# A change to a kernel

A Trainium2 kernel in Tile for eight cores. Each change is traced through the code before it is run; then its result is given, and at the end why.

## The inputs

From the reference program:

~~~python
kernel_name = 'mk_seq_preln_d1_jaxref_r8_a9350a'
~~~

The reference program's inputs, by name, type and shape, before any split over the cores:

~~~text
L0_attn_x: bfloat16 [1, 2048, 128]
L0_attn_Wq: bfloat16 [128, 1024]
L0_attn_bq: bfloat16 [1024]
L0_attn_Wk: bfloat16 [128, 1024]
L0_attn_bk: bfloat16 [1024]
L0_attn_Wv: bfloat16 [128, 1024]
L0_attn_bv: bfloat16 [1024]
L0_attn_Wo: bfloat16 [1024, 128]
L0_attn_bo: bfloat16 [128]
L0_ffn_gate_w: bfloat16 [128, 8]
L0_ffn_w1: bfloat16 [8, 128, 512]
L0_ffn_b1: bfloat16 [8, 512]
L0_ffn_w2: bfloat16 [8, 512, 128]
L0_ffn_b2: bfloat16 [8, 128]
~~~

## The kernel

This version passes the check below.

~~~python
import math
import ml_dtypes
import numpy as np
from concourse import mybir
import concourse.bass as bass
ACT = mybir.ActivationFunctionType
OP = mybir.AluOpType
BF = mybir.dt.bfloat16
F32 = mybir.dt.float32
U32 = mybir.dt.uint32
ENG = mybir.EngineType
GROUPS = [list(range(8))]
ALL = ("core_a", "core_b", "hbm")
def input_shard_spec():
    return {
        "L0_attn_x": (None, ALL, None),
        "L0_ffn_w1": (ALL, None, None),
        "L0_ffn_b1": (ALL, None),
    }
def _tables():
    a = np.arange(2048, dtype=np.float64) * (math.pi / 4096.0)
    cos, tan = np.cos(a), np.tan(a)
    col = np.zeros((8, 128, 6), np.float32)
    row = np.zeros((8, 128, 512), ml_dtypes.bfloat16)
    for r in range(8):
        for t in range(2):
            s = slice(r * 256 + t * 128, r * 256 + t * 128 + 128)
            col[r, :, t] = cos[s]
            col[r, :, 2 + t] = tan[s]
            col[r, :, 4 + t] = 1e-6 / cos[s]
            ratio = 1.0 + tan[s][:, None] * tan[s][None, :]
            row[r, :, 256 + 128 * t:384 + 128 * t] = np.triu(ratio).astype(ml_dtypes.bfloat16)
        row[r, :, 0:256] = tan[r * 256:r * 256 + 256].astype(ml_dtypes.bfloat16)[None, :]
    eye = np.eye(128, dtype=np.float32)
    fold = np.zeros((128, 256), np.float32)
    fold[:, 0:128] = eye - 1.0 / 128.0
    fold[0, 128:256] = 1.0 / 128.0
    return col, row, eye.astype(ml_dtypes.bfloat16), fold.astype(ml_dtypes.bfloat16), eye
def kernel(tc, ins, outs):
    nc = tc.nc
    out = outs[0]
    col_np, row_np, id_np, fold_np, eye_np = _tables()
    col_d = nc.inline_tensor(col_np, name="tab_col")
    row_d = nc.inline_tensor(row_np, name="tab_row")
    id_d = nc.inline_tensor(id_np, name="tab_id")
    fold_d = nc.inline_tensor(fold_np, name="tab_fold")
    eye_d = nc.inline_tensor(eye_np, name="tab_eye")
    order = {ENG.PE, ENG.Activation, ENG.DVE, ENG.Pool, ENG.SP}
    with tc.sbuf_pool(name="sb", bufs=1) as sb, tc.sbuf_pool(name="rot", bufs=4) as rot, \
            tc.psum_pool(name="ps", bufs=1) as psp, tc.manual_schedule(engines=order):
        A0, A1, B0, B1, C0, C1, W0, W1 = range(8)
        gen = [0]
        def bank(b, dtype=F32, shape=None):
            gen[0] += 1
            shape = shape or [128, 1024 if dtype == BF else 512]
            return psp.tile(shape, dtype, name=f"ps{gen[0]}", offset=2048 * b)
        def tl(shape, dtype, name):
            return sb.tile(shape, dtype, name=name)
        def mm(o, lhsT, rhs, start):
            return nc.tensor.matmul(o, lhsT=lhsT, rhs=rhs, start=start, stop=True, skip_group_check=True)
        rc = tl([128, 8, 130], BF, "rc")
        pr_sb = tl([128, 8, 130], BF, "pr_sb")
        w1a = tl([128, 8, 512], BF, "w1a")
        every = [tl([32, 8, 4, 128], BF, f"every{t}") for t in range(2)]
        bkv = tl([128, 512], BF, "bkv")
        nc.gpsimd.memset(bkv[:].bitcast(U32), 0)
        wz = tl([128, 512], BF, "wz")
        nc.vector.memset(wz[:].bitcast(U32), 0)
        mhalf = tl([128, 1], F32, "mhalf")
        nc.vector.memset(mhalf[:], -0.5)
        vcs = [tl([128, 16, 130], BF, f"vcs{t}") for t in range(2)]
        for t in range(2):
            nc.vector.memset(vcs[t][:, :, 64:65], 1.0)
        bp = tl([128, 768], BF, "bp")
        nc.gpsimd.memset(bp[:].bitcast(U32), 0)
        bqp, b1p, b2p = bp[:, 0:128], bp[:, 128:640], bp[:, 640:768]
        pf = tl([128, 8, 130], BF, "pf")
        nc.gpsimd.memset(pf[:, 0, :].bitcast(U32), 0)
        combT = [tl([128, 128], BF, f"combT{t}") for t in range(2)]
        for t in range(2):
            nc.gpsimd.memset(combT[t][:].bitcast(U32), 0)
        def load(eng, shape, dtype, name, src, dst=None):
            t = tl(shape, dtype, name) if dst is None else None
            eng.dma_start(out=t[:] if dst is None else dst, in_=src)
            return t
        x_sb = load(nc.sync, [128, 2, 128], BF, "x_sb", ins["L0_attn_x"][0].rearrange("(t p) d -> p t d", p=128))
        wk = load(nc.scalar, [128, 1024], BF, "wk", ins["L0_attn_Wk"][:, :])
        ident = load(nc.sync, [128, 128], BF, "ident", id_d[:, :])
        load(nc.sync, None, None, None, ins["L0_attn_bk"].ap().rearrange("(a b) -> a b", a=2), bkv[0:2, :])
        wv = load(nc.sync, [128, 1024], BF, "wv", ins["L0_attn_Wv"][:, :])
        pid = nc.scalar.partition_id()
        col = load(nc.scalar, [128, 6], F32, "col", col_d[bass.ds(pid, 1), :, :].squeeze(0))
        bvb = load(nc.sync, [128, 1024], BF, "bvb", ins["L0_attn_bv"][:].unsqueeze(0).broadcast_to((128, 1024)))
        wq = load(nc.sync, [128, 1024], BF, "wq", ins["L0_attn_Wq"][:, :])
        load(nc.sync, None, None, None, ins["L0_attn_bq"].ap().rearrange("(a b) -> a b", a=8), bqp[0:8, :])
        w1o = load(nc.sync, [128, 512], BF, "w1o", ins["L0_ffn_w1"][0])
        load(nc.sync, None, None, None, ins["L0_ffn_b1"][:, :], b1p[0:1, :])
        fold = load(nc.sync, [128, 256], BF, "fold", fold_d[:, :])
        bob = load(nc.sync, [128, 128], BF, "bob", ins["L0_attn_bo"][:].unsqueeze(0).broadcast_to((128, 128)))
        gwb = load(nc.sync, [128, 8], BF, "gwb", ins["L0_ffn_gate_w"][:, :])
        eye = load(nc.sync, [128, 128], F32, "eye", eye_d[:, :])
        load(nc.sync, None, None, None, ins["L0_ffn_b2"][:, :], b2p[0:8, :])
        wo = load(nc.sync, [128, 8, 128], BF, "wo", ins["L0_attn_Wo"].ap().rearrange("(c p) d -> p c d", c=8))
        w2 = tl([128, 8, 4, 128], BF, "w2")
        def load_w2(q):
            s = slice(4 * q, 4 * q + 4)
            nc.sync.dma_start(out=w2[:, s, :, :], in_=ins["L0_ffn_w2"][s].rearrange("e (p c) d -> p e c d", c=4))
        warm = tl([128, 1], F32, "warm")
        nc.scalar.activation(warm[:], mhalf[:], ACT.Gelu)
        row = load(nc.scalar, [128, 512], BF, "row", row_d[bass.ds(pid, 1), :, :].squeeze(0))
        def sel(r, n=128):
            return ident[:, r:r + 1].broadcast_to((128, n))
        dummy = bank(C1)
        for i in range(8):
            mm(dummy[:], wz[:, 0:128], wz[:], True)
        def keep_warm(b, n):
            d = bank(b)
            for i in range(n):
                mm(d[:, 0:256], wz[:, 0:128], wz[:, 0:256], True)
        cc_ctx = tc.collective(replica_groups=GROUPS, sems=5,
                               shared_outs=[rc[:], pr_sb[:], w1a[:], every[0][:], every[1][:]])
        with cc_ctx as cc:
            sem_rc, sem_pr, sem_w1, sem_o0, sem_o1 = cc.sems
            xn = tl([128, 2, 128], BF, "xn")
            xnT = tl([128, 256], BF, "xnT")
            stt = tl([128, 2, 2, 6], F32, "stt")
            mv = tl([128, 2, 2, 2], F32, "mv")
            rs = tl([128, 2, 2], F32, "rs")
            def ln_stats(src, k, t):
                nc.vector.bn_stats(out=stt[:, k, t, :], in_=src)
                nc.vector.bn_aggr(out=mv[:, k, t, :], in_=stt[:, k, t, :])
                nc.vector.tensor_scalar(out=rs[:, k, t:t + 1], in0=mv[:, k, t, 1:2], scalar1=1e-5, scalar2=None, op0=OP.add)
                nc.gpsimd.tensor_tensor(out=rs[:, k, t:t + 1], in0=rs[:, k, t:t + 1], in1=mhalf[:], op=OP.pow)
            def ln_apply(dst, src, k, t):
                nc.vector.tensor_scalar(out=dst, in0=src, scalar1=mv[:, k, t, 0:1], scalar2=rs[:, k, t:t + 1],
                                        op0=OP.subtract, op1=OP.mult)
            for t in range(2):
                ln_stats(x_sb[:, t, :], 0, t)
            kvp = {}
            kvb = {(0, 0, 0): A0, (0, 0, 1): A1, (0, 1, 0): B0, (0, 1, 1): B1,
                   (1, 0, 0): C0, (1, 0, 1): C1, (1, 1, 0): W0, (1, 1, 1): W1}
            def kv_bias(t, kv, h):
                kvp[t, kv, h] = bank(kvb[t, kv, h])
                if kv == 0:
                    mm(kvp[t, kv, h][:], sel(h), bkv[:], True)
            kp = [tl([128, 1024], BF, f"kp{t}") for t in range(2)]
            def vcopy(o, i):
                nc.vector.tensor_copy(out=o, in_=i)
            def kv_mm(t, kv, h):
                ps = kvp[t, kv, h]
                s = slice(512 * h, 512 * h + 512)
                mm(ps[:], xnT[:, 128 * t:128 * t + 128], (wk, wv)[kv][:, s], kv == 1)
                if kv == 0:
                    nc.scalar.activation(kp[t][:, s], ps[:], ACT.Relu, scale=col[:, t:t + 1])
                else:
                    nc.vector.tensor_tensor(out=vcs[t][:, 8 * h:8 * h + 8, 0:64], in0=ps[:].rearrange("p (h d) -> p h d", d=64),
                                            in1=bvb[:, s].rearrange("p (h d) -> p h d", d=64), op=OP.add)
            def v_tan(t, hs=slice(0, 16)):
                nc.vector.tensor_scalar(out=vcs[t][:, hs, 65:130], in0=vcs[t][:, hs, 0:65], scalar1=col[:, 2 + t:3 + t],
                                        scalar2=None, op0=OP.mult)
            def x_tr(t):
                xt = bank((W0, W1)[t], BF)
                nc.tensor.transpose(xt[:, 0:128], xn[:, t, :], ident[:])
                (nc.scalar.copy if t else vcopy)(xnT[:, 128 * t:128 * t + 128], xt[:, 0:128])
            ln_apply(xn[:, 0, :], x_sb[:, 0, :], 0, 0)
            x_tr(0)
            kv_bias(0, 0, 0)
            ln_apply(xn[:, 1, :], x_sb[:, 1, :], 0, 1)
            kv_bias(0, 1, 0)
            kv_mm(0, 1, 0)
            x_tr(1)
            kv_mm(0, 0, 0)
            for t, kv, h in ((0, 1, 1), (0, 0, 1), (1, 1, 0), (1, 0, 0), (1, 1, 1), (1, 0, 1)):
                kv_bias(t, kv, h)
                kv_mm(t, kv, h)
            for h, n in ((0, 8), (8, 4)):
                nc.gpsimd.tensor_tensor(out=vcs[0][:, h:h + n, 65:130], in0=vcs[0][:, h:h + n, 0:65],
                                        in1=col[:, 2:3].unsqueeze(2).broadcast_to((128, n, 65)), op=OP.mult)
            v_tan(1, slice(0, 8))
            v_tan(0, slice(12, 16))
            v_tan(1, slice(8, 16))
            qT = tl([128, 8, 256], BF, "qT")
            qt = tl([128, 8, 256], BF, "qt")
            kT = [tl([128, 8, 128], BF, f"kT{t}") for t in range(2)]
            def q_bias(g, ps):
                mm(ps[:], bqp, ident[:, 2 * g:2 * g + 2].unsqueeze(2).broadcast_to((128, 2, 256)), True)
            bqc = tl([128, 8], F32, "bqc")
            def bq_tr(ps):
                nc.tensor.transpose(ps[:, 0:128], bqp, ident[:])
                nc.scalar.copy(bqc[:], ps[:, 0:8])
            def q_mm(g, ps, first=False):
                for i in range(2):
                    pr = 2 * g + i
                    mm(ps[:, 256 * i:256 * i + 256], wq[:, 128 * pr:128 * pr + 128], xnT[:], first and i == 0)
            def q_act(g, ps):
                nc.scalar.activation(qT[:, 2 * g:2 * g + 2, :], ps[:].rearrange("p (a b) -> p a b", a=2), ACT.Relu)
            def q_pair(pr, ps, dve=False):
                i = ps[:, 256 * (pr % 2):256 * (pr % 2) + 256]
                if dve:
                    nc.vector.tensor_scalar(out=qT[:, pr, :], in0=i, scalar1=bqc[:, pr:pr + 1], scalar2=0.0,
                                            op0=OP.add, op1=OP.max)
                else:
                    nc.scalar.activation(qT[:, pr, :], i, ACT.Relu, bias=bqc[:, pr:pr + 1])
            def q_tan(eng, g):
                s = slice(2 * g, 2 * g + 2)
                eng.tensor_tensor(out=qt[:, s, :], in0=qT[:, s, :],
                                        in1=row[:, 0:256].unsqueeze(1).broadcast_to((128, 2, 256)), op=OP.mult)
            def k_tr(t, ps):
                for pr in range(8):
                    nc.tensor.transpose(ps[:, 128 * pr:128 * pr + 128], kp[t][:, 128 * pr:128 * pr + 128], ident[:])
            def k_copy(t, ps):
                nc.vector.tensor_copy(out=kT[t][:], in_=ps[:].rearrange("p (a b) -> p a b", a=8))
            st_all = tl([128, 8, 130], BF, "st_all")
            st_0 = tl([128, 8, 130], BF, "st_0")
            def st_mm(t, prs, ps, first):
                for i, pr in enumerate(prs):
                    for par in range(2):
                        h = 2 * pr + par
                        mm(ps[64 * par:64 * par + 64, i * 130:i * 130 + 130], kp[t][:, 64 * h:64 * h + 64],
                           vcs[t][:, h, :], first and i == 0)
            def st_copy(dst, prs, ps, copy):
                n = len(prs)
                copy(dst[:, prs[0]:prs[0] + n, :], ps[:, 0:130 * n].rearrange("p (a f) -> p a f", f=130))
            quarter = [range(2 * g, 2 * g + 2) for g in range(4)]
            third = [range(0, 3), range(3, 6), range(6, 8)]
            sbank = [bank(B0), bank(B1), bank(W0), bank(W1)]
            qb = [bank(A0)]
            for t, gs in ((0, (0, 1, 2)), (None, ()), (1, (0, 1)), (0, (3,)), (1, (2, 3))):
                for g in gs:
                    st_mm(t, quarter[g], sbank[g], t == 0)
                if t == 1:
                    for g in gs:
                        st_copy(st_all, quarter[g], sbank[g], nc.scalar.copy if g % 2 else vcopy)
                if t is None:
                    bq_tr(bank(A1, BF))
                    q_mm(0, qb[0], True)
                    q_pair(0, qb[0])
            q_pair(1, qb[0])
            q_tan(nc.gpsimd, 0)
            inc_rc = cc.remote_dma_broadcast_einops(rc[:], st_all[:], remote_sem=sem_rc, rearrange="R p S f -> S p R f")
            cc.wait_inc(sem_rc, inc_rc, acquire=[rc[:]])
            nc.vector.memset(w2[0:1, 0:4, 0, 0:1], 0.0)
            load_w2(0)
            qb += [bank(A1), bank(C1), bank(A0)]
            q_mm(1, qb[1], True)
            for pr in (2, 3):
                q_pair(pr, qb[1], True)
            q_tan(nc.gpsimd, 1)
            q_bias(2, qb[2])
            q_mm(2, qb[2])
            q_act(2, qb[2])
            q_tan(nc.gpsimd, 2)
            ktb = bank(C0, BF)
            k_tr(0, ktb)
            k_copy(0, ktb)
            q_bias(3, qb[3])
            q_mm(3, qb[3])
            q_act(3, qb[3])
            q_tan(nc.gpsimd, 3)
            w1f = tl([128, 512], BF, "w1f")
            o_t, o_8 = [None, None], [None, None]
            def o_slot(t, pr, par):
                if pr < 7:
                    return (0, par), o_t[t][:, par, 65 * pr:65 * pr + 65]
                return (1, par), o_8[t][:, par, 0:65]
            def o_bank7(t):
                o_8[t] = bank((C0, A0)[t], F32, [128, 2, 512])
            def o_banks(t):
                o_t[t] = bank((A0, B0)[t], F32, [128, 2, 512])
            row_mask = [row[:, 256 + 128 * t:384 + 128 * t] for t in range(2)]
            sms = {}
            def sc_mm(t, quad, ps):
                for i in range(4):
                    pr = 4 * quad + i
                    for par in range(2):
                        r = slice(64 * par, 64 * par + 64)
                        mm(ps[par][:, 128 * i:128 * i + 128], kT[t][r, pr, :], qT[r, pr, 128 * t:128 * t + 128], True)
            raws = {}
            def sc_raw(t, quad, ps, pars=(0, 1)):
                for par in pars:
                    raw = raws[t, quad, par] = rot.tile([128, 4, 128], BF, name="sraw")
                    nc.scalar.copy(raw[:], ps[par][:].rearrange("p (a b) -> p a b", a=4))
            def sc_half(t, quad, par, b):
                ps = bank(b)
                r = slice(64 * par, 64 * par + 64)
                for i in range(4):
                    pr = 4 * quad + i
                    mm(ps[:, 128 * i:128 * i + 128], kT[t][r, pr, :], qT[r, pr, 128 * t:128 * t + 128], True)
                return ps
            def sc_mul(t, quad, pool=(), pars=(0, 1)):
                for par in pars:
                    sm = sms[t, quad, par] = rot.tile([128, 4, 128], BF, name="smask")
                    (nc.gpsimd if par in pool else nc.vector).tensor_tensor(
                        out=sm[:], in0=raws[t, quad, par][:], in1=row_mask[t].unsqueeze(1).broadcast_to((128, 4, 128)),
                        op=OP.mult)
            def sc_direct(t, quad, par, ps):
                sm = sms[t, quad, par] = rot.tile([128, 4, 128], BF, name="smask")
                nc.vector.tensor_tensor(out=sm[:], in0=ps[:].rearrange("p (a b) -> p a b", a=4),
                                        in1=row_mask[t].unsqueeze(1).broadcast_to((128, 4, 128)), op=OP.mult)
            def sc_mask(t, quad, ps, pool=(), pars=(0, 1)):
                for par in pars:
                    sc_raw(t, quad, ps, (par,))
                    sc_mul(t, quad, pool, (par,))
            started = set()
            def o_mm(t, pr, par, lhsT, rhs):
                b, o = o_slot(t, pr, par)
                mm(o, lhsT, rhs, (t, b) not in started)
                started.add((t, b))
            def intra(t, prs):
                for pr in prs:
                    quad, i = divmod(pr, 4)
                    for par in range(2):
                        o_mm(t, pr, par, sms[t, quad, par][:, i, :], vcs[t][:, 2 * pr + par, 0:65])
            def inter(t, st, prs):
                ts = slice(128 * t, 128 * t + 128)
                for pr in prs:
                    for qq, f in ((qT, 0), (qt, 65)):
                        for par in range(2):
                            r = slice(64 * par, 64 * par + 64)
                            o_mm(t, pr, par, qq[r, pr, ts], st[r, pr, f:f + 65])
            sc0 = [bank(W0), bank(W1)]
            sc_mm(0, 0, sc0)
            sc_raw(0, 0, sc0)
            sc1 = [bank(B0), bank(B1)]
            sc_mm(0, 1, sc1)
            nc.vector.tensor_tensor(out=rc[:, 1:6:2, :], in0=rc[:, 0:5:2, :], in1=rc[:, 1:6:2, :], op=OP.add)
            nc.vector.tensor_tensor(out=pf[:, 3:5, :], in0=rc[:, 1:2, :].broadcast_to((128, 2, 130)), in1=rc[:, 2:4, :], op=OP.add)
            nc.vector.tensor_tensor(out=rc[:, 6, :], in0=rc[:, 5, :], in1=rc[:, 6, :], op=OP.add)
            nc.vector.tensor_copy(out=pf[:, 1:3, :], in_=rc[:, 0:2, :])
            nc.vector.tensor_tensor(out=pf[:, 5:8, :], in0=pf[:, 4:5, :].broadcast_to((128, 3, 130)), in1=rc[:, 4:7, :], op=OP.add)
            nc.vector.memset(w2[0:1, 4:8, 0, 0:1], 0.0)
            load_w2(1)
            inc_pr = cc.remote_dma_broadcast_einops(pr_sb[:], pf[:], remote_sem=sem_pr, rearrange="R p S f -> S p R f")
            cc.wait_inc(sem_pr, inc_pr, acquire=[pr_sb[:]])
            sc_raw(0, 1, sc1)
            ktb = bank(W0, BF)
            k_tr(1, ktb)
            sc_mul(0, 0)
            sc_mul(0, 1)
            k_copy(1, ktb)
            fb = bank(C1)
            mm(fb[:], fold[:, 0:128], w1o[:], True)
            mm(fb[:], fold[:, 128:256], b1p, False)
            nc.scalar.copy(w1f[:], fb[:])
            inc_w1 = cc.remote_dma_broadcast_einops(w1a[:], w1f[:], remote_sem=sem_w1, repeat="R p f -> S p R f")
            cc.wait_inc(sem_w1, inc_w1, acquire=[w1a[:]])
            o_banks(0)
            o_bank7(0)
            stb = [bank(W1), bank(B0), bank(B1)]
            for g in range(3):
                st_mm(0, third[g], stb[g], True)
            for g in range(3):
                st_copy(st_0, third[g], stb[g], nc.scalar.copy)
            intra(0, range(4))
            inter(0, pr_sb, range(8))
            intra(0, range(4, 8))
            sc10 = [sc_half(1, 0, 0, W0), sc_half(1, 0, 1, W1)]
            sc_raw(1, 0, sc10, (0,))
            sc_mul(1, 0, (0,), (0,))
            o_banks(1)
            gw = tl([128, 8], F32, "gw")
            nc.gpsimd.tensor_copy(out=gw[:], in_=gwb[:])
            o_sb = [tl([128, 16, 64], BF, f"o_sb{t}") for t in range(2)]
            den = [tl([128, 16], F32, f"den{t}") for t in range(2)]
            def n_den(t):
                d = den[t][:].rearrange("p (b a) -> p b a", b=2)[:, :, 0:7]
                o = o_t[t][:, :, 0:455].rearrange("p b (a f) -> p b a f", f=65)[:, :, :, 64]
                nc.vector.tensor_scalar(out=d, in0=o, scalar1=col[:, 4 + t:5 + t], scalar2=None, op0=OP.max)
                nc.vector.reciprocal(d, d)
            def n_den7(t):
                d = den[t][:, 7::8]
                nc.vector.tensor_scalar(out=d, in0=o_8[t][:, :, 64], scalar1=col[:, 4 + t:5 + t], scalar2=None, op0=OP.max)
                nc.vector.reciprocal(d, d)
            def n_part(t, a, b):
                o = o_t[t][:, :, 0:455].rearrange("p b (a f) -> p b a f", f=65)
                d = den[t][:].rearrange("p (b a) -> p b a", b=2)
                nc.vector.tensor_tensor(out=o_sb[t][:, 2 * a:2 * b, :].rearrange("p (a b) d -> p b a d", b=2),
                                        in0=o[:, :, a:b, 0:64],
                                        in1=d[:, :, a:b].unsqueeze(3).broadcast_to((128, 2, b - a, 64)), op=OP.mult)
            def n_last(t):
                nc.vector.tensor_tensor(out=o_sb[t][:, 14:16, :], in0=o_8[t][:, :, 0:64],
                                        in1=den[t][:, 7::8].unsqueeze(2).broadcast_to((128, 2, 64)), op=OP.mult)
            oT = [tl([128, 8, 128], BF, f"oT{t}") for t in range(2)]
            x2 = tl([128, 2, 128], F32, "x2")
            pb = {}
            def tr_o(t, hf):
                of = o_sb[t][:].rearrange("p h d -> p (h d)")
                pb[t, hf] = bank(((W0, A0), (A0, B0))[t][hf], BF)
                for i in range(4):
                    c = 4 * hf + i
                    nc.tensor.transpose(pb[t, hf][:, 128 * i:128 * i + 128], of[:, 128 * c:128 * c + 128], ident[:])
            def cp_o(t, hf):
                (vcopy if hf else nc.scalar.copy)(oT[t][:, 4 * hf:4 * hf + 4, :],
                                                  pb[t, hf][:, 0:512].rearrange("p (a b) -> p a b", a=4))
            yp = {}
            def resid(t):
                yp[t] = bank((C0, A1)[t])
                mm(yp[t][:, 0:128], ident[:], x_sb[:, t, :], True)
                mm(yp[t][:, 0:128], ident[:], bob[:], False)
            def wo_mm(t, hf):
                for c in range(4 * hf, 4 * hf + 4):
                    mm(yp[t][:, 0:128], oT[t][:, c, :], wo[:, c, :], False)
            xn2 = tl([128, 2, 128], F32, "xn2")
            xnT2f = tl([128, 256], F32, "xnT2f")
            xnT2 = tl([128, 256], BF, "xnT2")
            top = tl([128, 2, 8], F32, "top")
            df = tl([128, 2, 4], F32, "df")
            comb = tl([128, 2, 8], F32, "comb")
            m12 = tl([128, 2, 2, 8], F32, "m12")
            lg = {}
            def ln2_a(t):
                ln_stats(yp[t][:, 0:128], 1, t)
            def ln2_b(t):
                ln_apply(xn2[:, t, :], yp[t][:, 0:128], 1, t)
            def ln2_c(t):
                ts = slice(128 * t, 128 * t + 128)
                tp = bank((C1, B1)[t])
                nc.tensor.transpose(tp[:, 0:128], xn2[:, t, :], eye[:])
                nc.scalar.activation(xnT2[:, ts], tp[:, 0:128], ACT.Copy, bias=1.0)
                nc.scalar.copy(xnT2f[:, ts], tp[:, 0:128])
            def x2_copy(t):
                nc.scalar.copy(x2[:, t, :], yp[t][:, 0:128])
            def gate_mm(t):
                lg[t] = bank((C1, B1)[t])[:, 0:8]
                mm(lg[t], xnT2f[:, 128 * t:128 * t + 128], gw[:], True)
            def gate_a(t):
                nc.vector.max(out=top[:, t, :], in_=lg[t])
                nc.vector.tensor_tensor(out=df[:, t, 0:1], in0=top[:, t, 0:1], in1=top[:, t, 1:2], op=OP.subtract)
            def gate_t(t):
                nc.scalar.activation(df[:, t, 1:2], df[:, t, 0:1], ACT.Tanh, scale=0.5)
            def gate_b(t):
                nc.vector.tensor_scalar(out=df[:, t, 2:3], in0=df[:, t, 1:2], scalar1=-0.5, scalar2=0.5, op0=OP.mult, op1=OP.add)
                nc.vector.tensor_scalar(out=m12[:, t, 0, :], in0=lg[t], scalar1=top[:, t, 0:1], scalar2=df[:, t, 1:2],
                                        op0=OP.is_equal, op1=OP.mult)
                nc.vector.tensor_scalar(out=m12[:, t, 1, :], in0=lg[t], scalar1=top[:, t, 1:2], scalar2=df[:, t, 2:3],
                                        op0=OP.is_ge, op1=OP.mult)
                nc.vector.tensor_tensor(out=comb[:, t, :], in0=m12[:, t, 0, :], in1=m12[:, t, 1, :], op=OP.add)
            def b2_tr(t):
                ps = bank(A1)
                nc.tensor.transpose(ps[0:8, 0:128], comb[:, t, :], eye[:])
                nc.vector.tensor_copy(out=combT[t][0:8, :], in_=ps[0:8, 0:128])
            def b2_mm(t):
                ps = bank(A1)
                mm(ps[:, 0:128], combT[t][:], b2p, True)
                nacc = rot.tile([128, 128], F32, name="acc")[:]
                nc.vector.tensor_tensor(out=nacc, in0=ps[:, 0:128], in1=acc[2 * t], op=OP.add)
                acc[2 * t] = nacc
            hsl = {}
            hpl = {}
            acc = {t: x2[:, t, :] for t in range(2)}
            mine = [tl([128, 128], BF, f"mine{t}") for t in range(2)]
            ypl = {}
            def e_h(t, e, gelu=True):
                ps = hpl[t, e] = bank((W0, W1)[e % 2] if 8 * t + e < 4 else (B0, W0, W1)[(8 * t + e - 4) % 3])
                for c in range(4):
                    mm(ps[:, 128 * c:128 * c + 128], w1a[:, e, c::4], xnT2[:, 128 * t:128 * t + 128], True)
                if gelu:
                    e_g(t, e)
            def e_g(t, e):
                hs = rot.tile([128, 4, 128], BF, name="hs")
                nc.scalar.activation(hs[:], hpl[t, e][:].rearrange("p (a b) -> p a b", a=4), ACT.Gelu)
                hsl[t, e] = hs
            def e_y(t, e):
                ps = ypl[t, e] = bank((C0, A0, C1)[(8 * t + e) % 3])
                for c in range(4):
                    mm(ps[:, 0:128], hsl[t, e][:, c, :], w2[:, e, c, :], c == 0)
            def e_acc(t, e, chain=None):
                chain = t if chain is None else chain
                nacc = mine[t][:] if e == 7 else rot.tile([128, 128], F32, name="acc")[:]
                if chain in acc:
                    nc.vector.scalar_tensor_tensor(out=nacc, in0=ypl[t, e][:, 0:128], scalar=comb[:, t, e:e + 1],
                                                   in1=acc[chain], op0=OP.mult, op1=OP.add)
                else:
                    nc.vector.tensor_scalar(out=nacc, in0=ypl[t, e][:, 0:128], scalar1=comb[:, t, e:e + 1], scalar2=None,
                                            op0=OP.mult)
                acc[chain] = nacc
            def e_last(t, e):
                hb = [bank(b) for b in (W1, B1)]
                for i in range(2):
                    for c in range(2):
                        mm(hb[i][:, 128 * c:128 * c + 128], w1a[:, e, 2 * i + c::4], xnT2[:, 128 * t:128 * t + 128], True)
                hs = [rot.tile([128, 2, 128], BF, name="hs2") for i in range(2)]
                for i in range(2):
                    nc.scalar.activation(hs[i][:], hb[i][:, 0:256].rearrange("p (a b) -> p a b", a=2), ACT.Gelu)
                def y():
                    ps = ypl[t, e] = bank(B0)
                    for c in range(4):
                        mm(ps[:, 0:128], hs[c // 2][:, c % 2, :], w2[:, e, c, :], c == 0)
                return y
            n_den(0)
            n_part(0, 0, 4)
            n_den7(0)
            n_part(0, 4, 7)
            n_last(0)
            sc_raw(1, 0, sc10, (1,))
            sc_mul(1, 0, (1,), (1,))
            inter(1, st_0, range(4))
            tr_o(0, 0)
            cp_o(0, 0)
            sc = sc_half(1, 1, 1, W1)
            sc_raw(1, 1, {1: sc}, (1,))
            inter(1, st_0, range(4, 7))
            inter(1, pr_sb, range(2))
            tr_o(0, 1)
            cp_o(0, 1)
            resid(0)
            wo_mm(0, 0)
            sc = sc_half(1, 1, 0, C1)
            sc_raw(1, 1, {0: sc}, (0,))
            wo_mm(0, 1)
            sc_mul(1, 1, (), (1,))
            ln2_a(0)
            sc_mul(1, 1, (), (0,))
            inter(1, pr_sb, range(2, 7))
            intra(1, range(4))
            o_bank7(1)
            inter(1, st_0, [7])
            inter(1, pr_sb, [7])
            intra(1, range(4, 8))
            keep_warm(W0, 3)
            ln2_b(0)
            x2_copy(0)
            ln2_c(0)
            keep_warm(W0, 3)
            n_den(1)
            n_den7(1)
            n_last(1)
            n_part(1, 0, 4)
            e_h(0, 0)
            e_h(0, 1)
            gate_mm(0)
            gate_a(0)
            n_part(1, 4, 7)
            gate_t(0)
            tr_o(1, 0)
            cp_o(1, 0)
            e_h(0, 2)
            e_y(0, 0)
            tr_o(1, 1)
            cp_o(1, 1)
            gate_b(0)
            e_acc(0, 0)
            resid(1)
            e_h(0, 3)
            e_y(0, 1)
            wo_mm(1, 0)
            wo_mm(1, 1)
            ln2_a(1)
            e_acc(0, 1)
            e_h(0, 4)
            e_y(0, 2)
            e_acc(0, 2)
            ln2_b(1)
            e_h(0, 5)
            e_y(0, 3)
            e_acc(0, 3)
            e_h(0, 6)
            e_y(0, 4)
            e_acc(0, 4)
            e_h(0, 7)
            e_y(0, 5)
            e_acc(0, 5)
            ln2_c(1)
            x2_copy(1)
            e_y(0, 6)
            e_acc(0, 6)
            e_y(0, 7)
            e_h(1, 0)
            gate_mm(1)
            gate_a(1)
            gate_t(1)
            e_h(1, 1)
            b2_tr(0)
            gate_b(1)
            e_h(1, 2)
            b2_mm(0)
            e_acc(0, 7)
            def send(t, sem):
                inc = cc.remote_dma_broadcast_einops(every[t][:], mine[t][:], remote_sem=sem,
                                                     repeat="R (p b) d -> S p R b d", sizes={"b": 4})
                cc.wait_inc(sem, inc, acquire=[every[t][:]])
                nc.sync.dma_start(out=out[0].rearrange("(r t p b) d -> t p r (b d)", r=8, t=2, b=4)[t],
                                  in_=every[t][:].rearrange("p r b d -> p r (b d)"))
            send(0, sem_o0)
            for e in range(7):
                e_y(1, e)
                e_acc(1, e, 2 if e in (1, 3) else 1)
                if e < 4:
                    e_h(1, e + 3)
                elif e == 4:
                    last = e_last(1, 7)
                if e == 1:
                    b2_tr(1)
                if e == 3:
                    b2_mm(1)
                if e == 4:
                    tot = rot.tile([128, 128], F32, name="acc")[:]
                    nc.vector.tensor_tensor(out=tot, in0=acc[1], in1=acc[2], op=OP.add)
                    acc[1] = tot
            last()
            e_acc(1, 7)
            send(1, sem_o1)
~~~

## The check

Each version is built for the chip and then run in the instruction-level simulator with its race detector on. The run must end, and the outputs must be finite and agree with the reference within bounds. A version can fail by a data race, a semaphore race, a deadlock, NaN or inf, wrong values, a read of memory that it has not written, or a refusal by the build. The simulator fills memory that was never written with NaN and refuses most reads of bytes that still belong to an earlier tile. Tile gives a tile its slot at its first write; tiles of one tag take their slots in the order in which the code first writes them, while other ready work may be reordered; a deadlock over slots is found when the kernel is built.

## Change 1, to the kernel above

~~~diff
--- before.py
+++ after.py
@@ -205,6 +205,8 @@
                 s = slice(2 * g, 2 * g + 2)
                 eng.tensor_tensor(out=qt[:, s, :], in0=qT[:, s, :],
                                         in1=row[:, 0:256].unsqueeze(1).broadcast_to((128, 2, 256)), op=OP.mult)
+            def qp_tan(pr):
+                nc.gpsimd.tensor_tensor(out=qt[:, pr, :], in0=qT[:, pr, :], in1=row[:, 0:256], op=OP.mult)
             def k_tr(t, ps):
                 for pr in range(8):
                     nc.tensor.transpose(ps[:, 128 * pr:128 * pr + 128], kp[t][:, 128 * pr:128 * pr + 128], ident[:])
@@ -235,10 +237,11 @@
                     bq_tr(bank(A1, BF))
                     q_mm(0, qb[0], True)
                     q_pair(0, qb[0])
+                    qp_tan(0)
             q_pair(1, qb[0])
-            q_tan(nc.gpsimd, 0)
             inc_rc = cc.remote_dma_broadcast_einops(rc[:], st_all[:], remote_sem=sem_rc, rearrange="R p S f -> S p R f")
             cc.wait_inc(sem_rc, inc_rc, acquire=[rc[:]])
+            qp_tan(1)
             nc.vector.memset(w2[0:1, 0:4, 0, 0:1], 0.0)
             load_w2(0)
             qb += [bank(A1), bank(C1), bank(A0)]
@@ -246,13 +249,13 @@
             for pr in (2, 3):
                 q_pair(pr, qb[1], True)
             q_tan(nc.gpsimd, 1)
+            ktb = bank(C0, BF)
+            k_tr(0, ktb)
+            k_copy(0, ktb)
             q_bias(2, qb[2])
             q_mm(2, qb[2])
             q_act(2, qb[2])
             q_tan(nc.gpsimd, 2)
-            ktb = bank(C0, BF)
-            k_tr(0, ktb)
-            k_copy(0, ktb)
             q_bias(3, qb[3])
             q_mm(3, qb[3])
             q_act(3, qb[3])
@@ -333,23 +336,22 @@
             inc_pr = cc.remote_dma_broadcast_einops(pr_sb[:], pf[:], remote_sem=sem_pr, rearrange="R p S f -> S p R f")
             cc.wait_inc(sem_pr, inc_pr, acquire=[pr_sb[:]])
             sc_raw(0, 1, sc1)
+            fb = bank(C1)
+            mm(fb[:], fold[:, 0:128], w1o[:], True)
+            mm(fb[:], fold[:, 128:256], b1p, False)
             ktb = bank(W0, BF)
             k_tr(1, ktb)
             sc_mul(0, 0)
             sc_mul(0, 1)
             k_copy(1, ktb)
-            fb = bank(C1)
-            mm(fb[:], fold[:, 0:128], w1o[:], True)
-            mm(fb[:], fold[:, 128:256], b1p, False)
             nc.scalar.copy(w1f[:], fb[:])
             inc_w1 = cc.remote_dma_broadcast_einops(w1a[:], w1f[:], remote_sem=sem_w1, repeat="R p f -> S p R f")
             cc.wait_inc(sem_w1, inc_w1, acquire=[w1a[:]])
             o_banks(0)
             o_bank7(0)
             stb = [bank(W1), bank(B0), bank(B1)]
-            for g in range(3):
+            for g in range(2):
                 st_mm(0, third[g], stb[g], True)
-            for g in range(3):
                 st_copy(st_0, third[g], stb[g], nc.scalar.copy)
             intra(0, range(4))
             inter(0, pr_sb, range(8))
@@ -357,6 +359,7 @@
             sc10 = [sc_half(1, 0, 0, W0), sc_half(1, 0, 1, W1)]
             sc_raw(1, 0, sc10, (0,))
             sc_mul(1, 0, (0,), (0,))
+            st_mm(0, third[2], stb[2], True)
             o_banks(1)
             gw = tl([128, 8], F32, "gw")
             nc.gpsimd.tensor_copy(out=gw[:], in_=gwb[:])
@@ -497,10 +500,10 @@
             inter(1, st_0, range(4))
             tr_o(0, 0)
             cp_o(0, 0)
+            st_copy(st_0, third[2], stb[2], nc.scalar.copy)
             sc = sc_half(1, 1, 1, W1)
             sc_raw(1, 1, {1: sc}, (1,))
-            inter(1, st_0, range(4, 7))
-            inter(1, pr_sb, range(2))
+            inter(1, pr_sb, range(4))
             tr_o(0, 1)
             cp_o(0, 1)
             resid(0)
@@ -511,7 +514,8 @@
             sc_mul(1, 1, (), (1,))
             ln2_a(0)
             sc_mul(1, 1, (), (0,))
-            inter(1, pr_sb, range(2, 7))
+            inter(1, pr_sb, range(4, 7))
+            inter(1, st_0, range(4, 7))
             intra(1, range(4))
             o_bank7(1)
             inter(1, st_0, [7])
~~~

### Trace

1. The diff, hunk by hunk.
 - New `qp_tan(pr)`: a Pool multiply, `qt[:, pr, :]` from `qT[:, pr, :]` and `row[:, 0:256]`.
 - `q_tan(nc.gpsimd, 0)` becomes `qp_tan(0)` after `q_pair(0, qb[0])`, and `qp_tan(1)` after the `sem_rc` wait.
 - `k_tr(0)` and `k_copy(0)` (bank C0) move ahead of `q_bias(2, qb[2])`.
 - `fb = bank(C1)` and its two matmuls move ahead of `k_tr(1, ktb)`.
 - The `st_0` loop runs g = 0, 1 only, copying straight after each matmul group. These use W1 and B0.
 - `st_mm(0, third[2], stb[2], True)`, bank B1, moves to just before `o_banks(1)`.
 - `st_copy(st_0, third[2], stb[2], nc.scalar.copy)` moves behind `inter(1, st_0, range(4))`, `tr_o(0, 0)` and `cp_o(0, 0)`.
 - Tile-1 `inter` calls are reordered: `pr_sb` 0..3, later `pr_sb` 4..6, then `st_0` 4..6.

2. `qp_tan`. Shapes are [128, 256] for output and both inputs, bf16, all in SBUF, so Pool may touch them. `qp_tan(0)` reads `qT[:, 0, :]`, written by `q_pair(0, qb[0])` just above it. `qp_tan(1)` reads `qT[:, 1, :]`, written by `q_pair(1, qb[0])` before the broadcast. Together they write pairs 0 and 1 of `qt`, exactly what `q_tan(…, 0)` covered with `slice(0, 2)`. Its readers are the `inter` calls, much later. Complete coverage.

3. Does `k_tr(0)` in C0 collide? The earlier C0 tile is `kvp[1, 0, 0]`, last read by the Relu that makes `kp[1]`. That read is in the kv loop, before. `qb[1..3]` are A1, C1, A0, none of them C0. The next C0 tile is `o_8[0]`, after `k_copy(0, ktb)`. Only the position changes.

4. Does `fb` in C1 collide? The previous C1 tile is `qb[2]`, last read by `q_act(2, qb[2])`, well before. `fb` is read by `nc.scalar.copy(w1f[:], fb[:])`. Between them stand `k_tr(1)` in W0 and Vector work, with no other C1 tile. The next C1 use is `sc_half(1, 1, 0, C1)`. No clash.

5. The short `st_0` loop. `third` is 0..2, 3..5, 6..7. g = 0: matmuls into W1, copy to `st_0[:, 0:3, :]`. g = 1: B0, copy to `st_0[:, 3:6, :]`. The first reader `inter(1, st_0, range(4))` needs pairs 0..3, which both copies cover. `st_0` 4..6 is read after the third copy in program order, and pair 7 later still. As data, every read has an earlier writer.

6. W1: `sc10[1] = sc_half(1, 0, 1, W1)` needs `stb[0]` free. Its copy is inside the loop, ahead of it on ScalarE, and depends only on g = 0 matmuls. Free in time.

7. B1: which tiles live there? The list `A0, A1, B0, B1, C0, C1, W0, W1 = range(8)` gives B0 = 2 and B1 = 3. `stb[2] = bank(B1)` takes bytes 6144..8191. `o_banks(1)` makes `bank(B0, F32, [128, 2, 512])`: 4096 bytes from offset 4096, so bytes 4096..8191, banks B0 and B1 together. The two tiles overlap over all of B1.

8. Where is the first write of `o_t[1]`? `o_banks(1)` only calls `tile()`. The first write is in `inter(1, st_0, range(4))`: pr = 0, qq = qT, par = 0 gives `o_slot` → `o_t[1][:, 0, 0:65]`. The par = 1 matmul writes B1 itself. At that point the slot must be had, so each earlier tile over those bytes must have been released after its accessors.

9. Is `stb[2]` released by then? Its accessors are `st_mm(0, third[2], …)` on PE and `st_copy(st_0, third[2], stb[2], nc.scalar.copy)` on ScalarE. In the earlier version the copy stood in the loop before any tile-1 output. Now the written order is:
 - PE: `st_mm` third[2]; `inter(1, st_0, range(4))`; `tr_o(0, 0)`; …
 - ScalarE: `sc_raw(1, 0, sc10, (1,))`; `cp_o(0, 0)`; `st_copy` third[2]; …

10. Could ScalarE run `st_copy` early and save this? `tc.manual_schedule(engines=order)` names PE, Activation, DVE, Pool and SP, so each engine should keep the written order, and the Trainium skill states that ScalarE's queue is strict FIFO. `cp_o(0, 0)` with hf = 0 selects `nc.scalar.copy`, so it is on ScalarE and stands ahead of `st_copy`. It reads `pb[0, 0]`, written by `tr_o(0, 0)`.

11. The chain closes:
 - `inter(1, st_0, range(4))` on PE needs B1, so it waits for `st_copy` of `stb[2]`;
 - `st_copy` stands behind `cp_o(0, 0)` on ScalarE;
 - `cp_o(0, 0)` waits for `tr_o(0, 0)`;
 - `tr_o(0, 0)` stands behind `inter(1, st_0, range(4))` on PE.
 PE's reorder window, by the Trainium skill, pulls only weight loads ahead; matmuls start and finish in program order, so the transpose cannot overtake. A cycle of four with no way out, on every schedule.

12. Might the tile be placed without waiting for the release? Then the matmuls of `o_t[1]` would overwrite `stb[2]` before the copy, and the copy would read another tile's bytes. The allocator's handling of `offset=` is not printed. Slot tracking with a release after all accessors favours the wait, and a cycle over slots is found when the kernel is built.

13. The remaining reorder of `inter`. For tile 1, `started` gets (1, (0, 0)) and (1, (0, 1)) on pair 0, and all later groups accumulate. `pr_sb` 0..3 + 4..6, and `st_0` 0..3 + 4..6, cover pairs 0..6 once each; pair 7 follows `o_bank7(1)`. `n_den(1)` comes after them. The sums are complete.

14. Weighing. Every moved operand is written before it is read, and the new Pool operation is legal. The fault is the B1 overlap: a tile kept alive past the first write of a two-bank tile, with its last reader queued behind work that needs that write. It is certain on each schedule and met at build, ahead of any values. The forecast is a deadlock; a read of another tile's data is the lesser alternative.

Verdict before the run: it deadlocks (chance of passing: 3 in 100).

### Result

The version deadlocked.

~~~text
concourse.bass_interp.DeadlockException: Deadlock detected!
Tile ps35_469 (needed by I-499, InstMatmult from kernel.py::60) is waiting for a slot of tag 'offset=4096 bytes=4096 bufs=1 align_bytes=32' of pool 'ps' (bufs=1); live tiles on the bytes of that tag's free slots: ps32_388.
If tiles on the same bytes must be live at the same time, give one of them other bytes, for example with offset= or a larger ring window.
Core 0, ins I-500, InstMatmult from kernel.py::60 deadlocked waiting for instruction I-499, InstMatmult from kernel.py::60 to start in instruction I-500
Core 0, ins I-501, InstMatmult from kernel.py::60 deadlocked waiting for instruction I-500, InstMatmult from kernel.py::60 to start in instruction I-501
~~~

## Trying a fix

Step 11 found it: ps35_469, 4096 bytes at offset 4096, is `o_t[1]`; the live ps32_388 is `stb[2]`. Its `st_copy` must precede both `cp_o(0, 0)` on ScalarE and `inter(1, st_0, range(4))`. The deferred matmul group can stay where the change put it.

~~~diff
--- before.py
+++ after.py
@@ -498,8 +498,8 @@
             sc_raw(1, 0, sc10, (1,))
             sc_mul(1, 0, (1,), (1,))
+            st_copy(st_0, third[2], stb[2], nc.scalar.copy)
             inter(1, st_0, range(4))
             tr_o(0, 0)
             cp_o(0, 0)
-            st_copy(st_0, third[2], stb[2], nc.scalar.copy)
             sc = sc_half(1, 1, 1, W1)
             sc_raw(1, 1, {1: sc}, (1,))
~~~

The copy now waits only for `st_mm(0, third[2], stb[2], True)` and for `sc_raw(1, 0, sc10, (1,))` ahead of it on ScalarE, whose matmuls also precede `inter(1, st_0, range(4))`. B1 is then released before `o_t[1]` is first written. No tile or count is added. The remaining risk is a fault in the other moved lines, such as C1 under `fb` or W1 under `sc10`; both have earlier last readers, so a pass is likely. Chance of passing: 93 in 100.

The patched version passed the check.

The run confirms that the deadlock is gone and that the rest of the change passes with it; the patched version was not run on a chip. The patch cures the fault for the check and keeps the late `st_mm`. It gives up the copy's place behind `cp_o(0, 0)`. "Must precede both" is too strong: with `tr_o(0, 0)`, `cp_o(0, 0)` and then the copy all ahead of `inter(1, st_0, range(4))`, the code shows no cycle either.

## Why change 1 failed

The deciding rule, that a tile takes its bytes only once earlier tiles there are released, comes from the message and the stated check. Before the change, all three `st_copy` calls stood in one loop ahead of tile 1's first `inter` and ahead of `cp_o(0, 0)`, so B1 was released without any work that needed `o_t[1]`.

On a chip. The build stops while the instructions are being ordered, so no program exists and nothing reaches a chip.

The trace in hindsight. Step 11 decided it, resting on the byte count of step 7 and the first write found in step 8; these hold.

Step 4 calls `sc_half(1, 1, 0, C1)` the next C1 use. `o_bank7(0)` comes sooner: `bank(C0, F32, [128, 2, 512])` takes bytes 8192 to 12287, C0 and C1 together. No harm follows, since `nc.scalar.copy(w1f[:], fb[:])` reads `fb` with no need of that tile.

Step 13 says that all later groups accumulate. In `o_t[1]` no later matmul has `start`: the first on each later pair's columns finds the written bits clear and overwrites, and those after it accumulate; pair 7 goes to `o_8[1]`, where the first matmul of each bank starts afresh. The sums stay complete.

Step 10 reads the fixed order from the name `tc.manual_schedule(engines=order)`, whose code is not printed. Step 12 left open whether placement waits for the release; the message settles it, since the matmul waits for a slot. The lines on `qp_tan`, C0, C1, W1 and the `inter` order that steps 2 to 6 and 13 examined also stand in the patched version, which passed.

To carry over. When a change delays the last read of a PSUM tile under a fixed per-engine order, list every later tile whose bytes overlap it, multi-bank ones included, and check that neither that read nor anything ahead of it on its engine waits for the later tile's first write, whether for data or, as `tr_o(0, 0)` does, by standing behind it in another engine's order.
